# A change to a kernel

A Trainium2 kernel in raw Bass. Each change is traced through the code before it is run; then its result is given, and at the end why.

## The inputs

From the reference program:

~~~python
kernel_name = 'mk_gnn_preln_d1_gnn_r8_851e41'
_drawn_inputs = setup_inputs
def setup_inputs(seed: int=0):
    np.random.seed(seed)
    _w = jnp.asarray
    def _rec_inputs():
        import jax
        import jax.numpy as jnp
        _gk = jax.random.key(seed)
        x = -0.000202 + 1 * jax.random.normal(jax.random.fold_in(_gk, 1), (12500, 128), jnp.float32)
        src = jax.random.randint(jax.random.fold_in(_gk, 2), (200000,), 0, 12500, jnp.int32)
        dst = jnp.minimum((12500 * jax.random.uniform(jax.random.fold_in(_gk, 3), (200000,)) ** 2.0).astype(jnp.int32), 99999)
        _o = jnp.argsort(dst, stable=True)
        src = src[_o]
        dst = dst[_o]
        edge_attr_64 = 0.000155561 + 1.00019 * jax.random.normal(jax.random.fold_in(_gk, 11), (200000, 64), jnp.float32)
        return (x, src, dst, edge_attr_64)
    x, src, dst, edge_attr_64 = _rec_inputs()
    def _L0_gnn_setup():
        import jax, jax.numpy as jnp
        import numpy as np
        N_NODES, N_EDGES = (6250, 75000)
        NODE_DIM, EDGE_DIM = (128, 64)
        H, HD = (4, 32)
        key = jax.random.key(seed)
        k = jax.random.split(key, 6)
        node_features = jax.random.normal(k[0], (N_NODES, NODE_DIM), jnp.float32)
        edge_indices = jax.random.randint(k[1], (2, N_EDGES), 0, N_NODES, jnp.int32)
        edge_features = jax.random.normal(k[2], (N_EDGES, EDGE_DIM), jnp.float32)
        W_node = jax.random.normal(k[3], (H * HD, NODE_DIM), jnp.float32) / np.sqrt(NODE_DIM).astype(np.float32)
        W_edge = jax.random.normal(k[4], (H * HD, EDGE_DIM), jnp.float32) / np.sqrt(EDGE_DIM).astype(np.float32)
        a = jax.random.normal(k[5], (H, 3 * HD), jnp.float32)
        return {'node_features': node_features, 'edge_indices': edge_indices, 'edge_features': edge_features, 'W_node': W_node, 'W_edge': W_edge, 'a': a}
    _L0_gnn_all = _L0_gnn_setup()
    _L0_gnn_in = {k: v for k, v in _L0_gnn_all.items() if k in ('W_node', 'W_edge', 'a')}
    del _L0_gnn_all
    return {'x': x, 'src': src, 'dst': dst, 'edge_attr_64': edge_attr_64, 'L0_gnn_W_node': _L0_gnn_in['W_node'], 'L0_gnn_W_edge': _L0_gnn_in['W_edge'], 'L0_gnn_a': _L0_gnn_in['a']}
def setup_inputs(seed=0):
    import zlib
    import numpy as np
    out = dict(_drawn_inputs(seed))
    spreads = {}
    factors = {}
    for name, (base, spread) in spreads.items():
        noise = np.random.default_rng([zlib.crc32(name.encode()), seed]).standard_normal(out[name].shape)
        drawn = base * np.exp(spread * noise) if base else spread * noise
        out[name] = jnp.asarray(drawn.astype(out[name].dtype))
    for name, factor in factors.items():
        out[name] = (out[name] * factor).astype(out[name].dtype)
    return out
~~~

## The kernel

This version passes the check below. Parts that the changes do not touch are left out, as marked.

~~~python
import concourse.bass as bass
from concourse import mybir
from contextlib import ExitStack
N_NODES, N_EDGES, NODE_DIM, EDGE_DIM = 12500, 200000, 128, 64
HEADS, HD = 4, 32
P = 128
N_BLOCKS = -(-N_NODES // P)
N_TILES = -(-N_EDGES // P)
TB = -(-(N_TILES + N_BLOCKS - 1) // P)
NS = TB * P
G = 32
GS = G // 2
NG = NS // G
HG = HEADS * G
C = 32
NTG = -(-N_TILES // G)
AHEAD = 6
NCH = TB
LAST = GS - (NS - (N_TILES + N_BLOCKS - 1))
CG = P // G
ROW = NODE_DIM + HEADS
HC = HD + 2
ACC = HEADS * HC + 1
SPAN = 3
TROW = P + 2
RING = 32
BLK = 8
READY = 4
BATCH = 8
NB_TILES = -(-N_TILES // BLK)
BEYOND = 1024
XBUF = 4
DEEP = 4
HALF = 6
PAD_DST = 127 << 8
NODE_GROUP = 7
N_NODE_GROUPS = N_BLOCKS // NODE_GROUP
EPS = 1e-5
def gat_kernel(nc, x, src, tiles, tile_ends, ea, w_node, w_edge, a, out):
# ... lines 40 to 43 left out
    ds = bass.ds
# ... lines 45 to 50 stand in the diff
            return ctx.enter_context(nc.sbuf_tensor(name, shape, dt))
        def pb(name, shape, dt=f32):
            return ctx.enter_context(nc.psum_tensor(name, shape, dt))
        def sem(name):
            return ctx.enter_context(nc.semaphore(name))
        acc = sb("acc", [P, (N_BLOCKS + SPAN) * ACC], f32)
# ... lines 57 to 66 stand in the diff
        sel = sb("sel", [P, NCH, 2 * P], bf16)
        sel_f = sb("sel_f", [P, 2, P], f32)
        edge_t = sb("edge_t", [P, 2, HEADS, P], f32)
        src_i = sb("src_i", [P, N_TILES], i32)
        rel_s = sb("rel_s", [P, NS], bf16)
        last_s = sb("last_s", [P, NS], bf16)
        block_1h = sb("block_1h", [P, NS], bf16)
# ... lines 74 to 85 stand in the diff
        tgt_t = sb("tgt_t", [P, 3 * HEADS, P], bf16)
        tgt_slot = sb("tgt_slot", [P, 3 * HEADS, G], bf16)
        te, zs, z, arg_t, arg, enm, m = (sb(n, [P, HG], f32) for n in ("te", "zs", "z", "arg_t", "arg", "enm", "m"))
        keys, keys_t = (sb(n, [P, C], bf16) for n in ("keys", "keys_t"))
        first_eq, last_eq = (sb(n, [P, C], f32) for n in ("first_eq", "last_eq"))
        same = sb("same", [P, HG + 1], f32)
        rmax, rm1, mx, from_first, from_last = (sb(n, [P, HG], f32) for n in ("rmax", "rm1", "mx", "from_first", "from_last"))
        ends = sb("ends", [P, 2, C], f32)
        ends_t = sb("ends_t", [P, 2 * C], f32)
        ends_back, cols = (sb(n, [P, 3 * C], f32) for n in ("ends_back", "cols"))
        chunk_max, chunk_out = sb("chunk_max", [HEADS, 2 * (P + 1)], f32), sb("chunk_out", [HEADS, 3 * (P + 1)], f32)
        fcont, mfwd, mbase = (sb(n, [HEADS, P + 1], f32) for n in ("fcont", "mfwd", "mbase"))
        alpha = sb("alpha", [P, HEADS], f32)
        bank = [pb(f"bank{i}", [P, 512]) for i in range(6)]
        ps_oht = pb("ps_oht", [P, GS, P], bf16)
# ... lines 101 to 110 stand in the diff
        in_vals = N_BLOCKS * HEADS
        tgt_parts = vals_flat[:, in_vals:in_vals + 3 * N_BLOCKS * HEADS // 2].bitcast(bf16).rearrange("p (i b h) -> p i b h", i=3, h=HEADS)
# ... lines 113 to 118 stand in the diff
        def eattr_loaded(t):
            return (s_ea[t % 2], 16 * (t // 2 + 1)) if t < AHEAD else (s_ea[0], 16 * (t - AHEAD // 2 + 1))
# ... lines 121 to 124 left out
        with ExitStack() as stage:
            def ssem(name):
                return stage.enter_context(nc.semaphore(name))
            def ssb(name, shape, dt):
                return stage.enter_context(nc.sbuf_tensor(name, shape, dt))
            W = NODE_GROUP
            WP = NODE_DIM + 2 * HEADS
            WD = W * NODE_DIM
            xg, hn = ([gath_flat[:, n * WD:(n + 1) * WD].rearrange("p (w d) -> p w d", w=W) for n in ns] for ns in (range(XBUF), range(XBUF, XBUF + 2)))
# ... lines 134 to 141 stand in the diff
            n_ = {n: ssem("node_" + n) for n in node_names}
            s_x, s_rows = [ssem(f"x_loaded{q}") for q in range(XBUF)], [ssem(f"rows_stored{q}") for q in range(2)]
# ... lines 144 to 148 left out
            def tile_form(t, first):
                return home(t, first, NS // 2).bitcast(bf16).rearrange("p (c x) -> p c x", c=TB)
# ... lines 151 to 166 left out
            tile_bytes = tile_words.bitcast(u8).rearrange("p (c x b) -> p c x b", c=TB, b=4)
# ... lines 168 to 184 stand in the diff
            ps_rstd = ps_oht[:, :, :].rearrange("p s c -> p (s c)").bitcast(f32)[:, 512:512 + DEEP * W].rearrange("p (q w) -> p q w", w=W)
            ps_pair = ps_oht[:, :, :].rearrange("p s c -> p (s c)").bitcast(f32)
# ... lines 187 to 190 left out
            s_tiles, s_parts, s_last, s_diag, s_bps, s_bout = ssem("tiles_loaded"), ssem("tile_bytes_cast"), ssem("last_made"), ssem("blocks_on_diagonal"), ssem("blocks_spread"), ssem("blocks_out")
            s_slots, s_slots_out, s_brow = ssem("slots_made"), ssem("slots_out"), ssem("block_row_made")
            s_first, s_flags, s_flags_out, s_fi = ssem("first_keys_spread"), ssem("flags_made"), ssem("flags_stored"), ssem("first_ind_made")
# ... lines 194 to 204 stand in the diff
                @block_.sync
                def _(sp):
# ... lines 207 to 227 left out
                    for t in range(2):
# ... lines 229 to 234 stand in the diff
                @block_.gpsimd
                def _(pool):
# ... lines 237 to 245 left out
                    pool.iota(i_pcol, pattern=[[1, 1]], base=0, channel_multiplier=1).then_inc(s_iota, 1)
                    pool.memset(ident[:, :], 0.0).then_inc(s_id0, 1)
                    pool.wait_ge(s_id0, 1)
# ... lines 249 to 261 stand in the diff
                    for q in range(2):
                        pool.wait_ge(s_rows[q], 16 * (N_NODE_GROUPS // 2))
# ... lines 264 to 270 stand in the diff
                    step = [0]
# ... lines 272 to 432 left out
                def _(act):
# ... lines 434 to 519 left out
                    for j in range(len(JOBS)):
                        slots_out(j)
                        if j >= SPREAD_AT and j - SPREAD_AT < NQ:
# ... lines 523 to 528 stand in the diff
                    def turn(g):
# ... lines 530 to 612 left out
                    for j in range(len(JOBS)):
                        slots_of(j)
                        if j >= SPREAD_AT and j - SPREAD_AT < NQ:
                            spread(j - SPREAD_AT)
# ... lines 617 to 622 stand in the diff
        N_OUT = N_BLOCKS // OW
        ADDED = 2
        FLAT = OW * NODE_DIM
        row_half = RING * ROW
# ... lines 627 to 654 stand in the diff
                    self.n = n
# ... lines 656 to 659 left out
            BATCHES = [list(range(t, min(t + SPAN, GS))) for t in range(0, GS, SPAN)]
# ... lines 661 to 677 stand in the diff
                for n in range(NG):
                    body(Group(n), n > 0, n + 1 < NG, n + 2 < NG)
                finish(Group(NG - 1))
            with nc.Block() as block:
                @block.sync
                def _(sp):
# ... lines 684 to 753 left out
                    def finish(g):
                        sp.wait_ge(s["vals"], 2 * g.n)
# ... lines 756 to 762 stand in the diff
                def _(pool):
# ... lines 764 to 774 left out
                def _(pe):
                    T = nc.tensor
                    places = {}
                    def slot_targets(g):
# ... lines 779 to 785 stand in the diff
                        for c in range(3 * HEADS):
                            last = T.matmul(ps_tgt_slot[:, c * G:(c + 1) * G], tgt_t[0:N_BLOCKS, c, :],
                                            block_1h[0:N_BLOCKS, ds(g.n * G, G)], start=True, stop=True)
                        last.then_inc(s["tgt_slot_ps"], 1)
                    def edge_scores(t, targets_copied, turned_copied):
                        if targets_copied:
                            pe.wait_ge(s["tgt_slot"], targets_copied)
                        if turned_copied:
                            pe.wait_ge(s["edge_t"], turned_copied)
                        if t:
                            pe.wait_ge(s["edge_out"], t)
                        pe.wait_ge(*eattr_loaded(t))
                        for c in range(4):
                            last = T.matmul(ps_edge, w_eatt[:, c, :], eattr_of(t)[:, c, :], start=(c == 0), stop=(c == 3))
# ... lines 800 to 850 stand in the diff
                            last = T.transpose(ps_oht[0:N_BLOCKS, c, :], tgt_parts[:, c // HEADS, :, c % HEADS], ident_b[:, :])
                        last.then_inc(s["tgt_ps"], 1)
                        for t in range(2):
                            edge_scores(t, 0, 0)
# ... lines 855 to 864 stand in the diff
                        slot_targets(g + 1)
                    def body(g, prev, nxt, second):
# ... lines 867 to 889 stand in the diff
                    S = nc.scalar
                    def edge_scores_out(t):
                        act.wait_ge(s["edge_ps"], t + 1)
# ... lines 893 to 898 left out
                    def cast_sel(c):
                        if c:
                            act.wait_ge(s["edge_turned"], c)
                            S.copy(sel_f[:, 0, :], sel[:, c - 1, P:2 * P])
                        S.copy(sel_f[:, 1, :], sel[:, c, 0:P]).then_inc(s["sel_cast"], 1)
                    def turned_out(c):
                        act.wait_ge(s["edge_turned"], c + 1)
# ... lines 906 to 922 stand in the diff
                        act.wait_ge(s["m"], g.n + 1)
                        if not g.first:
                            act.wait_ge(s["vals"], 2 * g.n)
                        S.activation(enm[:, :], m[:, :], ACT.Exp, scale=-1.0).then_inc(s["enm"], 1)
                    def rescale_factor(g):
                        act.wait_ge(s["cols"], g.n + 1)
                        if not g.first:
# ... lines 930 to 969 stand in the diff
                    def by_head(t, inner):
                        return t.rearrange("p (h e) -> p h e", e=inner)
                    def slots(g):
                        return ds(g.n * G, G)
# ... lines 974 to 980 stand in the diff
                        V.tensor_copy(keys[:, :], rel_s[:, slots(g)]).then_inc(s["keys"], 1)
                        dve.wait_ge(s["keys"], g.n + 1)
                        V.transpose(keys_t[:, :], keys[:, :]).then_inc(s["keys_t"], 1)
                        dve.wait_ge(s["keys_t"], g.n + 1)
                        V.tensor_tensor(by_head(same[:, 0:P], C)[:, :, 1:C], keys_t[:, 1:C].unsqueeze(1).broadcast_to((P, HEADS, C - 1)),
                                        keys_t[:, 0:C - 1].unsqueeze(1).broadcast_to((P, HEADS, C - 1)), ALU.is_equal).then_inc(s["same"], 1)
                        V.tensor_tensor(first_eq[:, :], keys_t[:, :], keys_t[:, 0:1].broadcast_to((P, C)), ALU.is_equal).then_inc(s["first_eq"], 1)
                        V.tensor_tensor(last_eq[:, :], keys_t[:, :], keys_t[:, C - 1:C].broadcast_to((P, C)), ALU.is_equal).then_inc(s["last_eq"], 1)
                    def scores(g):
# ... lines 990 to 1002 left out
                        V.scalar_tensor_tensor(out=zs[:, :], in0=z[:, :], scalar=0.2, in1=z[:, :], op0=ALU.mult, op1=ALU.max).then_inc(s["lrelu"], 1)
                        dve.wait_ge(s["lrelu"], g.n + 1)
                        V.transpose(ps_att, zs[:, :]).then_inc(s["att"], 1)
# ... lines 1006 to 1014 stand in the diff
                        dve.wait_ge(s["ends"], g.n + 1)
                        V.transpose(ends_t[:, :], ends[:, :, :].rearrange("p e c -> p (e c)")).then_inc(s["ends_t"], 1)
# ... lines 1017 to 1026 left out
                        V.tensor_tensor(fcont[:, 0:P], chunk_max[:, 0:P], flag[:, 0:P], ALU.mult).then_inc(s["fcont"], 1)
# ... lines 1028 to 1049 left out
                        V.tensor_copy(chunk_max[:, P:P + 1], chunk_out[:, 2 * P:2 * P + 1]).then_inc(s["carry"], 1)
# ... lines 1051 to 1057 left out
                        V.tensor_tensor(rm1[:, :], rmax[:, :], from_first[:, :], ALU.max).then_inc(s["rm1"], 1)
# ... lines 1059 to 1068 left out
                    def half_of(t, a):
# ... lines 1070 to 1082 stand in the diff
                        V.tensor_copy(vh[:, :, :, HD], ex).then_inc(s["vals_ex"], 1)
                        dve.wait_ge(s["enm"], g.n + 1)
                        V.tensor_tensor(vh[:, :, :, HD + 1], half_of(enm[:, :], a)[:, 0:count, :],
                                        last_s[:, ds(g.n * G + a * GS, count)].unsqueeze(2).broadcast_to((P, count, HEADS)), ALU.mult).then_inc(s["vals"], 1)
                    def block_acc(b, wide=1):
                        return acc_b[:, ds(b, wide), :].rearrange("p b c -> p (b c)")
                    def window_places():
                        halves = block_row[0:1, :].rearrange("p (n j) -> p n j", j=GS)[:, :, 0:PAIRED].rearrange("p n (b i) -> p n b i", i=SPAN)
                        later = halves[:, :, :, 1:SPAN]
# ... lines 1092 to 1155 stand in the diff
            def ssb(name, shape, dt):
                return stage.enter_context(nc.sbuf_tensor(name, shape, dt))
# ... lines 1158 to 1237 left out
    ends = np.full((3, NS), PAD_DST, np.int32)
# ... lines 1239 to 1241 left out
    ends = np.ascontiguousarray(ends.reshape(3, TB, P).transpose(2, 0, 1))
# ... lines 1243 to 1255 left out
~~~

## The check

Each version is built for the chip and then run in the instruction-level simulator with its race detector on. The run must end, and the outputs must be finite and agree with the reference within bounds. A version can fail by a data race, a semaphore race, a deadlock, NaN or inf, wrong values, a read of memory that it has not written, or a refusal by the build. The simulator fills memory that was never written with NaN and refuses most reads of bytes that still belong to an earlier tile.

## Change 1, to the kernel above

~~~diff
--- before.py
+++ after.py
@@ -45,6 +45,7 @@
     table = nc.dram_tensor("node_table", [N_BLOCKS * P, ROW], f32, kind="Internal").ap()
     edge_rows = nc.dram_tensor("edge_scores", [NTG * G, HEADS * P], f32, kind="Internal").ap()
     flags = nc.dram_tensor("chunk_flags", [2, NG, P], f32, kind="Internal").ap()
+    key_rows = nc.dram_tensor("key_rows", [NS, P], bf16, kind="Internal").ap()
     ctx = ExitStack()
     with ctx:
         def sb(name, shape, dt):
@@ -57,10 +58,9 @@
         acc_b = acc[:, :].rearrange("p (b c) -> p b c", c=ACC)
         gath = sb("gath", [P, RING + 3 * GS, ROW], f32)
         ring, halves = gath[:, 0:RING, :], gath[:, RING:, :].rearrange("p (h j) r -> p h j r", h=3)
-        vals = sb("vals", [P, GS, ACC], f32)
-        onehot_b = sb("onehot_b", [P, 2, G, P], bf16)
-        onehot = sb("onehot", [P, 3, 3, P], f32)
-        onehot_t = sb("onehot_t", [P, GS, P], bf16)
+        vals = sb("vals", [P, 2, GS, ACC], f32)
+        onehot = sb("onehot", [P, 2, GS, P], f32)
+        onehot_t = sb("onehot_t", [P, G, P], bf16)
         eattr = sb("eattr", [P, 4, 4 * P], f32)
         edge_out = sb("edge_out", [G, 2, 4 * P], f32)
         edge_s = sb("edge_s", [P, 2, HEADS, P], f32)
@@ -74,12 +74,12 @@
         first_ind = sb("first_ind", [P, NG], f32)
         rows_i = sb("rows_i", [97, NS], i32)
         block_row, place_row, ready_row, reuse_row = rows_i[0:1, :], rows_i[32:33, :], rows_i[64:65, 0:READY * (NS // BATCH)], rows_i[96:97, 0:NS // BLK]
+        first_row = rows_i[96:97, NS // BLK:NS // BLK + 2 * NG * 8]
         flag_row = sb("flag_row", [HEADS, 2, 2, P + 1], f32)
         ident = sb("ident", [P, P], f32)
         ident_b = sb("ident_b", [P, P], bf16)
         iota = sb("iota", [P, 2 * P], f32)
         pcol = sb("pcol", [P, 1], f32)
-        ones = sb("ones", [HEADS, P], f32)
         zero_b = sb("zero_b", [P, P], bf16)
         w_proj = sb("w_proj", [P, NODE_DIM + 2 * HEADS], f32)
         w_eatt = sb("w_eatt", [P, 4, G], f32)
@@ -101,10 +101,9 @@
         def v3(t, cols):
             return t.rearrange("p (a c) -> p a c", c=cols)
         gath_flat = gath[:, :, :].rearrange("p s r -> p (s r)")
-        oh_flat = onehot_b[:, :, :, :].rearrange("p a s r -> p (a s r)").bitcast(f32)
+        oh_flat = onehot[:, :, :, :].rearrange("p a s r -> p (a s r)")
         ea_flat = eattr[:, :, :].rearrange("p s r -> p (s r)")
-        of_flat = onehot[:, :, :, :].rearrange("p a s r -> p (a s r)")
-        vals_flat = vals[:, :, :].rearrange("p s c -> p (s c)")
+        vals_flat = vals[:, :, :, :].rearrange("p a s c -> p (a s c)")
         third = RING * ROW + 2 * GS * ROW
         eattr_b = gath_flat[:, third:third + 16 * P].rearrange("p (c e) -> p c e", c=4)
         tgt = vals_flat[:, 0:N_BLOCKS * HEADS].rearrange("p (b h) -> p b h", h=HEADS)
@@ -113,6 +112,7 @@
         in_vals += 3 * N_BLOCKS * HEADS // 2
         s_ea = [sem(f"eattr_loaded{q}") for q in range(2)]
         s_g = [sem(f"tiles_gathered{q}") for q in range(READY)]
+        s_keys_stored = sem("key_rows_stored")
         FRONT = 2 * BLK
         def eattr_of(t):
             return eattr_b if t < AHEAD and t % 2 else eattr
@@ -134,8 +134,14 @@
             hn_t = [gath_flat[:, n * WD:(n + 1) * WD] for n in (XBUF + 2, XBUF + 3)]
             rows = oh_flat[:, 0:2 * W * WP].rearrange("p (q w r) -> p q w r", q=2, w=W)
             tres = oh_flat[:, 2 * W * WP:2 * W * WP + 2 * N_BLOCKS * HEADS].rearrange("p (a b) -> p a b", a=2)
-            mv = ssb("mv", [P, DEEP, W, 2], f32)
-            st = ssb("st", [P, 3, DEEP, W], f32)
+            in_second = [GS * ACC]
+            def second(words):
+                first = in_second[0]
+                in_second[0] += words
+                assert in_second[0] <= 2 * GS * ACC
+                return vals_flat[:, first:first + words]
+            mv = second(DEEP * W * 2).rearrange("p (q w s) -> p q w s", q=DEEP, w=W)
+            st = second(3 * DEEP * W).rearrange("p (i q w) -> p i q w", i=3, q=DEEP)
             std, rstd, shift = (st[:, i, :, :] for i in range(3))
             eps, warm = ssb("eps", [P, 1], f32), ssb("warm", [P, 1], f32)
             node_names = "bn mv std rstd rstd_ps shift hn_pool hn_dve hn_act hn_t_ps hn_t h_ps rows tgt".split()
@@ -168,17 +174,18 @@
             val_diag = tile_form(vals_flat, in_vals)
             ends_rhs, ones_f = home(vals_flat, in_vals + NS // 2, NS // BLK), home(vals_flat, in_vals + NS // 2 + NS // BLK, P)
             dst_lo, dst_hi = tile_form(gath_flat, in_gath), tile_form(oh_flat, in_oh)
-            last_tile, diag = tile_form(of_flat, 0), tile_form(ot_flat, 0)
+            last_tile, diag = tile_form(ot_flat, NS // 2), tile_form(ot_flat, 0)
             tri = home(gath_flat, in_gath + NS // 2, P // 2).bitcast(bf16)
             step1 = home(gath_flat, in_gath + NS // 2 + P // 2, 2 * P)
             i_iota, i_pcol = (home(acc, TB * TROW + a, n).bitcast(i32) for a, n in ((0, 2 * P), (2 * P, 1)))
-            ones_b, less_b = ssb("ones_b", [P, P], bf16), ssb("less_b", [P, P], bf16)
-            t13 = ssb("t13", [P, 12, TB], f32)
+            ones_b, less_b = second(P // 2).bitcast(bf16), second(P // 2).bitcast(bf16)
+            key_out = second(NS // 2).bitcast(bf16).rearrange("p (c e) -> p c e", c=TB)
+            t13 = second(12 * TB).rearrange("p (i c) -> p i c", i=12)
             span, real, cnt, tot, before, end, slot_block, block, same_block, unit, low, tile_lag = (t13[:, i, :] for i in range(12))
-            carry = ssb("carry", [P, TB + 1], f32)
-            cnt_b = ssb("cnt_b", [P, TB], bf16)
-            tile_cols = ssb("tile_cols", [P, 2, TB, NC], bf16)
-            chunk_flags = ssb("flag_cols", [P, 2, TB, 4], f32)
+            carry = second(TB + 1)
+            cnt_b = second(TB // 2 + 1).bitcast(bf16)[:, 0:TB]
+            tile_cols = second(TB * NC).bitcast(bf16).rearrange("p (q c v) -> p q c v", q=2, c=TB)
+            chunk_flags = second(2 * TB * 4).rearrange("p (e c x) -> p e c x", e=2, c=TB)
             flag_rows = edge_t[0:2 * TB, 0, :, :].rearrange("r h e -> r (h e)").rearrange("r (s x) -> r s x", x=4)
             b5 = bank[5]
             ps_cols = b5[:, 2 * P:2 * P + NC * TB]
@@ -194,11 +201,12 @@
             s_split, s_eps, s_tcols = ssem("tgt_split"), ssem("eps_made"), ssem("tile_columns_made")
             s_src, s_lag, s_lag_ps, s_lag_row = ssem("src_loaded"), ssem("tile_lags_on_diagonal"), ssem("tile_lags_spread"), ssem("tile_lag_rows_out")
             s_ones_f, s_ready = ssem("slot_ends_made"), ssem("batch_ends_offset")
+            s_key_ps, s_key_out = ssem("keys_turned"), ssem("key_rows_made")
             QUADS = [(c, min(c + 4, TB)) for c in range(0, TB, 4)]
             NQ = len(QUADS)
             SPREAD_AT = 3
             ON_DVE, ON_ACT = 3, 1
-            JOBS = [("last", 0), ("last", 1), ("flags", 0), ("rel", 0), ("last", 2), ("rel", 1), ("rel", 2), ("last", 3), ("rel", 3)]
+            JOBS = [("last", 0), ("last", 1), ("flags", 0), ("rel", 0), ("last", 2), ("rel", 1), ("rel", 2), ("rel", 3), ("last", 3)]
             LAG_BANK = bank[0:NQ]
             LAST_LAG = N_TILES - 1 - (TB - 1) * P
             with nc.Block() as block_:
@@ -229,6 +237,8 @@
                         sp.dma_start(eattr_of(t).rearrange("p c n -> p (c n)"), ea[t * P:(t + 1) * P, :]).then_inc(s_ea[t], 16)
                     sp.wait_ge(s_slots_out, JOBS.index(("flags", 0)) + 1)
                     sp.dma_start(flags.rearrange("e (c q) n -> (e c) (q n)", q=CG), flag_rows[:, :, :].rearrange("r s x -> r (s x)")).then_inc(s_flags_out, 16)
+                    sp.wait_ge(s_key_out, 2)
+                    sp.dma_start(key_rows.rearrange("(c x) e -> x c e", x=P), key_out[:, :, :]).then_inc(s_keys_stored, 16)
                     for q in range(2):
                         sp.wait_ge(s_rows[q], 16 * (N_NODE_GROUPS // 2))
                     sp.wait_ge(s_flags_out, 16)
@@ -249,13 +259,13 @@
                     pool.affine_select(out=ident[:, :], in_=ident[:, :], compare_op=ALU.not_equal, fill=1.0,
                                        base=0, pattern=[[-1, P]], channel_multiplier=1).then_inc(s_id, 1)
                     pool.memset(w_eatt[:, :, :], 0.0).then_inc(s_set, 1)
-                    small = [zero_b, ones, same, flag_row, chunk_max, chunk_out, fcont, ends, ends_back]
+                    small = [zero_b, same, flag_row, chunk_max, chunk_out, fcont, ends, ends_back]
                     cuts = [in_acc + (acc.shape[1] - in_acc) * n // 10 for n in range(11)]
                     for g in range(1, N_NODE_GROUPS):
                         normalise(g)
                         if g >= 2 and small:
                             t = small.pop()
-                            pool.memset(t.ap(), 1.0 if t is ones else 0.0).then_inc(s_set, 1)
+                            pool.memset(t.ap(), 0.0).then_inc(s_set, 1)
                         if 3 <= g < 13:
                             pool.memset(acc[:, cuts[g - 3]:cuts[g - 2]], 0.0).then_inc(s_set, 1)
                     pool.wait_ge(n_["hn_t_ps"], N_NODE_GROUPS)
@@ -264,7 +274,7 @@
                     pool.wait_ge(s_src, 16)
                     for t in range(FRONT):
                         gather(t)
-                    pool.wait_ge(s_set, 20)
+                    pool.wait_ge(s_set, 19)
                 @block_.vector
                 def _(dve):
                     V = nc.vector
@@ -523,6 +533,9 @@
                             block_row_out(j - SPREAD_AT)
                         if j == SPREAD_AT:
                             lag_rows_out()
+                    act.wait_ge(s_key_ps, 1)
+                    for c0, c1 in ((0, 8), (8, TB)):
+                        S.copy(key_out[:, c0:c1, :], ps_oht[:, c0:c1, :]).then_inc(s_key_out, 1)
                 @block_.tensor
                 def _(pe):
                     T = nc.tensor
@@ -617,6 +630,9 @@
                         if j == SPREAD_AT:
                             spread_lags()
                     pe.wait_ge(s_slots_out, len(JOBS))
+                    for c in range(TB):
+                        last = T.transpose(ps_oht[:, c, :], rel_s[:, c * P:(c + 1) * P], ident_b[:, :])
+                    last.then_inc(s_key_ps, 1)
                     pe.wait_ge(s_brow, NQ)
                     T.matmul(b5[:, 0:NG], ones_b[0:1, :], rel_s[0:1, 0:NS:G], start=True, stop=True).then_inc(s_first, 1)
         OW = 2 * NODE_GROUP
@@ -627,28 +643,30 @@
         result = [gath_flat[:, row_half + FLAT:row_half + 2 * FLAT], gath_flat[:, FLAT:2 * FLAT]]
         x_again = dict(zip(range(ADDED, N_OUT), (ea_flat[:, 0:FLAT], gath_flat[:, third:third + FLAT], gath_flat[:, 0:FLAT], oh_flat[:, 0:FLAT],
                                                  gath_flat[:, row_half:row_half + FLAT])))
-        vals_end = gath_flat[:, FLAT:FLAT + GS * ACC].rearrange("p (s c) -> p s c", c=ACC)
         x_out = x.rearrange("p (g n) -> g p n", n=FLAT)
         out_g = out.rearrange("p (g n) -> g p n", n=FLAT)
         s_again = {g: sem(f"x_again{g}") for g in x_again}
         s_copied = sem("x_copied_to_out")
         COPY_AT = [NG - 12 + 2 * n for n in range(ADDED)]
         E_BANK, SLOT_BANK, WORK_BANK = bank[0], bank[1], bank[5]
-        SUM_BANK = bank[2:5]
+        ps_pair = ps_oht[:, :, :].rearrange("p s c -> p (s c)").bitcast(f32)
+        SUM_HOME = [*bank[2:5], ps_pair[:, 0:512], ps_pair[:, 512:1024], WORK_BANK[:, 2 * P:2 * P + ACC]]
         ps_te = E_BANK[:, 0:3 * HG]
         ps_edge = SLOT_BANK[0:G, :]
         ps_turned = SLOT_BANK[:, :].rearrange("p (h s) -> p h s", h=HEADS)
         ps_tgt_slot = SLOT_BANK[:, 0:3 * HEADS * G]
-        ps_iota, ps_ex, ps_att, ps_fmax = (WORK_BANK[:, n * P:(n + 1) * P] for n in range(4))
+        ps_ex, ps_att = (WORK_BANK[:, n * P:(n + 1) * P] for n in range(2))
+        ps_iota = E_BANK[:, 3 * HG:3 * HG + P]
         with ExitStack() as stage:
             def ssem(name):
                 return stage.enter_context(nc.semaphore(name))
             s_er = [ssem(f"edge_scores_stored{q}") for q in range(2)]
             s_et = ssem("edge_rows_loaded")
             s_fl = [ssem(f"flags_loaded{r}") for r in range(2)]
-            names = ("sel_cast tgt_ps tgt_t te zs edge_ps edge_out edge_turned edge_t onehot oht_ps oht tgt_slot_ps tgt_slot scores_ps iota z lrelu att fwd rmax ends ends_t ends_row "
+            s_kl = ssem("key_rows_loaded")
+            names = ("sel_cast tgt_ps tgt_t te zs edge_ps edge_out edge_turned edge_t onehot apart oht tgt_slot_ps tgt_slot scores_ps iota z lrelu att fwd rmax ends ends_t ends_row "
                      "fcont mfwd mbase mrun cfirst ends_back cols keys keys_t same first_eq last_eq from_first rm1 from_last mx m arg_t arg "
-                     "ex enm drop carry alpha scaled vals_h vals_ex vals cast sum_ps added copied").split()
+                     "ex enm drop carry alpha scaled vals_h vals_ex vals sum_ps added copied").split()
             s = {n: ssem(n) for n in names}
             class Group:
                 def __init__(self, n):
@@ -661,17 +679,20 @@
             NB = len(BATCHES)
             PAIRED = GS // SPAN * SPAN
             s_place = ssem("places_made")
-            def weighted(g, a):
-                return vals_end if g.n + 1 == NG and a == 0 else vals
             def done_batches(g, a, b):
                 return (2 * g.n + a) * NB + b + 1
-            def row_values(g, a, engine, most):
+            def window_values(g, a):
                 values = []
                 for part in range(GS // 8):
                     _, v = nc.values_load_multi_w_load_instructions(
-                        block_row[:, ds(g.n * G + a * GS + 8 * part, 8)], engines=[engine], min_val=0,
-                        max_val=most, skip_runtime_bounds_check_because="both kinds of entries are clamped when the row is made")
+                        block_row[:, ds(g.n * G + a * GS + 8 * part, 8)], engines=[mybir.EngineType.PE], min_val=0, max_val=(SPAN - 1) * ACC,
+                        skip_runtime_bounds_check_because="both kinds of entries are clamped when the row is made")
                     values += v
+                return values
+            def first_blocks(g, a):
+                _, values = nc.values_load_multi_w_load_instructions(
+                    first_row[:, ds((2 * g.n + a) * 8, NB)], engines=[mybir.EngineType.DVE], min_val=0, max_val=N_BLOCKS,
+                    skip_runtime_bounds_check_because="the entries are copies of blocks, clamped when their row is made")
                 return values
             def iterations(eng, start, body, finish):
                 start(Group(0))
@@ -756,7 +777,7 @@
                         sp.wait_ge(s["copied"], 16 * NS)
                         for n in range(ADDED + 1, ADDED + 3):
                             sp.dma_start(x_again[n], x_out[n, :, :]).then_inc(s_again[n], 16)
-                        sp.wait_ge(s["cast"], 2 * NB * g.n)
+                        sp.wait_ge(s["sum_ps"], done_batches(g, 0, NB - 1))
                         sp.dma_start(x_again[ADDED + 3], x_out[ADDED + 3, :, :]).then_inc(s_again[ADDED + 3], 16)
                     iterations(sp, start, body, finish)
                 @block.gpsimd
@@ -779,7 +800,7 @@
                         if not g.first:
                             pe.wait_ge(s["tgt_slot"], g.n)
                             pe.wait_ge(s["edge_out"], min(g.n + AHEAD - 1, NTG))
-                            pe.wait_ge(s["edge_t"], max(g.n - 2, 0) // CG + 1)
+                            pe.wait_ge(s["edge_t"], min((g.n - 1) // CG + 1, NCH))
                         else:
                             pe.wait_ge(s["tgt_t"], 1)
                             pe.wait_ge(s["edge_out"], 2)
@@ -800,51 +821,38 @@
                         last.then_inc(s["edge_ps"], 1)
                     def turn_edges(c, targets_copied):
                         pe.wait_ge(s["tgt_slot"], targets_copied)
-                        pe.wait_ge(s["edge_out"], min(CG * c + AHEAD, NTG) if c else AHEAD - 2)
+                        pe.wait_ge(s["edge_out"], min(CG * c + AHEAD - 1, NTG) if c else AHEAD - 2)
                         pe.wait_ge(s_et, 16 * (c + 1))
                         pe.wait_ge(s["sel_cast"], c + 1)
                         for h in range(HEADS):
                             for k in range(max(c - 1, 0), c + 1):
                                 last = T.matmul(ps_turned[:, h, :], edge_s[:, k % 2, h, :], sel_f[:, k - c + 1, :], start=(k == max(c - 1, 0)), stop=(k == c))
                         last.then_inc(s["edge_turned"], 1)
-                    def onehot_transposes(g, a):
-                        pe.wait_ge(s["onehot"], g.n * 2 + a + 1)
-                        if not (g.first and a == 0):
-                            pe.wait_ge(s["oht"], g.n * 2 + a)
-                        for j in range(GS):
-                            last = T.transpose(ps_oht[:, j, :], onehot_b[:, g.r, a * GS + j, :], ident_b[:, :])
-                        last.then_inc(s["oht_ps"], 1)
-                    def target_parts(g, a):
-                        pe.wait_ge(s["oht"], g.n * 2 + a + 1)
-                        if a == 0:
-                            pe.wait_ge(s["tgt_slot"], g.n + 1)
-                            if not g.first:
-                                pe.wait_ge(s["te"], g.n)
-                            if g.n >= 2:
-                                pe.wait_ge(s["alpha"], g.n - 1)
-                        for j in range(GS):
-                            slot = a * GS + j
-                            last = T.matmul(ps_te[:, 3 * HEADS * slot:3 * HEADS * (slot + 1)], onehot_t[:, j, :], tgt_slot[:, :, slot],
+                    def target_parts(g):
+                        pe.wait_ge(s["oht"], g.n + 1)
+                        pe.wait_ge(s["tgt_slot"], g.n + 1)
+                        if not g.first:
+                            pe.wait_ge(s["te"], g.n)
+                        for slot in range(G):
+                            last = T.matmul(ps_te[:, 3 * HEADS * slot:3 * HEADS * (slot + 1)], onehot_t[:, slot, :], tgt_slot[:, :, slot],
                                             start=True, stop=True)
-                        if a == 1:
-                            last.then_inc(s["scores_ps"], 1)
+                        last.then_inc(s["scores_ps"], 1)
                     def sums(g, a, batches):
                         if 0 in batches:
                             if g.first and a == 0:
                                 pe.wait_ge(s_place, 2)
-                            places[g.n, a] = row_values(g, a, mybir.EngineType.PE, (SPAN - 1) * ACC)
+                            places[g.n, a] = window_values(g, a)
+                            pe.wait_ge(s["vals"], g.n * 2 + a + 1)
+                            pe.wait_ge(s["onehot"], g.n * 2 + a + 1)
                         for b in batches:
-                            if b == 0:
-                                pe.wait_ge(s["vals"], g.n * 2 + a + 1)
-                            pe.wait_ge(s["cast"], g.n * (2 * NB) + (a * NB + b + 1))
-                            if not (g.first and a == 0 and b < 3):
-                                pe.wait_ge(s["added"], done_batches(g, a, b - 3))
-                            into, wide = SUM_BANK[b % 3], len(BATCHES[b]) > 1
+                            if not (g.first and a == 0):
+                                pe.wait_ge(s["added"], done_batches(g, a, b - NB))
+                            into, wide = SUM_HOME[b], len(BATCHES[b]) > 1
                             if wide:
                                 T.matmul(into[:, 0:SPAN * ACC], zero_b[:, :], block_1h[:, 0:SPAN * ACC], start=True, stop=False)
                             for j in BATCHES[b]:
                                 at = into[:, ds(places[g.n, a][j], ACC)] if j % SPAN else into[:, 0:ACC]
-                                last = T.matmul(at, onehot[:, b % 3, j % 3, :], weighted(g, a)[:, j, :], start=not wide, stop=j == BATCHES[b][-1])
+                                last = T.matmul(at, onehot[:, a, j, :], vals[:, a, j, :], start=not wide, stop=j == BATCHES[b][-1])
                             last.then_inc(s["sum_ps"], 1)
                     def start(g):
                         for c in range(3 * HEADS):
@@ -855,10 +863,7 @@
                         slot_targets(g)
                         for t in range(2, AHEAD - 2):
                             edge_scores(t, 1, 0)
-                        onehot_transposes(g, 0)
-                        target_parts(g, 0)
-                        onehot_transposes(g, 1)
-                        target_parts(g, 1)
+                        target_parts(g)
                         turn_edges(0, 1)
                         for t in range(AHEAD - 2, AHEAD):
                             edge_scores(t, 1, 1)
@@ -867,23 +872,17 @@
                         if prev:
                             sums(g + -1, 1, range(3))
                         if nxt:
-                            onehot_transposes(g + 1, 0)
-                        if g.n + AHEAD < NTG:
-                            edge_scores(g.n + AHEAD, g.n + 2, g.n // CG + 1)
-                        if nxt:
-                            target_parts(g + 1, 0)
+                            target_parts(g + 1)
                         if prev:
                             sums(g + -1, 1, range(3, NB))
-                        if nxt:
-                            onehot_transposes(g + 1, 1)
+                        if g.n + AHEAD < NTG:
+                            edge_scores(g.n + AHEAD, g.n + 2, (g.n + 1) // CG + 1)
                         sums(g, 0, range(3))
-                        if nxt:
-                            target_parts(g + 1, 1)
                         if second:
                             slot_targets(g + 2)
-                        if nxt and (g.n + 1) % CG == 0:
-                            turn_edges((g.n + 1) // CG, min(g.n + 3, NG))
                         sums(g, 0, range(3, NB))
+                        if (g.n + 2) % CG == 0 and (g.n + 2) // CG < NCH:
+                            turn_edges((g.n + 2) // CG, min(g.n + 3, NG))
                     iterations(pe, start, body, lambda g: sums(g, 1, range(LAST // 3)))
                 @block.scalar
                 def _(act):
@@ -906,17 +905,18 @@
                         if c >= 2:
                             act.wait_ge(s["z"], CG * (c - 1))
                         S.copy(edge_t[:, c % 2, :, :], ps_turned).then_inc(s["edge_t"], 1)
-                    def onehot_out(g, a):
-                        act.wait_ge(s["oht_ps"], g.n * 2 + a + 1)
-                        S.copy(onehot_t[:, :, :], ps_oht[:, :, :]).then_inc(s["oht"], 1)
-                    def casts(g, a, batches):
-                        if 0 in batches:
-                            act.wait_ge(s["onehot"], g.n * 2 + a + 1)
-                        for b in batches:
-                            if not (g.first and a == 0 and b < 3):
-                                act.wait_ge(s["sum_ps"], g.n * (2 * NB) + (a * NB + b - 2))
-                            j, w = BATCHES[b][0], len(BATCHES[b])
-                            S.copy(onehot[:, b % 3, 0:w, :], onehot_b[:, g.r, a * GS + j:a * GS + j + w, :]).then_inc(s["cast"], 1)
+                    def load_keys(g):
+                        if g.first:
+                            act.wait_ge(s_keys_stored, 16)
+                        else:
+                            act.wait_ge(s["scores_ps"], g.n)
+                        act.dma_start(onehot_t[:, :, :].rearrange("p s e -> p (s e)"),
+                                      key_rows[g.n * G:(g.n + 1) * G, :].rearrange("(o s) e -> o (s e)", o=1).broadcast_to((P, G * P))).then_inc(s_kl, 16)
+                    def compare_keys(g):
+                        act.wait_ge(s_kl, 16 * (g.n + 1))
+                        S.activation(onehot_t[:, :, :], onehot_t[:, :, :], ACT.Abs, bias=pcol[:, 0:1], scale=-1.0).then_inc(s["apart"], 1)
+                        act.wait_ge(s["apart"], g.n + 1)
+                        S.activation(onehot_t[:, :, :], onehot_t[:, :, :], ACT.Relu, bias=iota[:, 1:2], scale=-1.0).then_inc(s["oht"], 1)
                     def exponentials(g):
                         act.wait_ge(s["arg"], g.n + 1)
                         S.activation(ps_ex, arg[:, :], ACT.Exp).then_inc(s["ex"], 1)
@@ -930,40 +930,35 @@
                             act.wait_ge(s["scaled"], g.n)
                         S.activation(alpha[:, :], cols[:, 2 * C:2 * C + HEADS], ACT.Exp, scale=first_ind[:, ds(g.n, 1)]).then_inc(s["alpha"], 1)
                     def start(g):
+                        load_keys(g)
                         cast_sel(0)
                         for t in range(2):
                             edge_scores_out(t)
                         targets_out(g)
                         for t in range(2, AHEAD - 2):
                             edge_scores_out(t)
-                        onehot_out(g, 0)
-                        onehot_out(g, 1)
+                        compare_keys(g)
                         turned_out(0)
+                        load_keys(g + 1)
                         for t in range(AHEAD - 2, AHEAD):
                             edge_scores_out(t)
                         targets_out(g + 1)
+                        compare_keys(g + 1)
                     def body(g, prev, nxt, second):
-                        if prev:
-                            casts(g + -1, 1, range(3))
-                        if nxt:
-                            onehot_out(g + 1, 0)
+                        if (g.n + 1) % CG == 0 and (g.n + 1) // CG < NCH:
+                            turned_out((g.n + 1) // CG)
+                        exponentials(g)
+                        rescale_factor(g)
+                        if (g.n + 2) % CG == 0 and (g.n + 2) // CG < NCH:
+                            cast_sel((g.n + 2) // CG)
+                        if second:
+                            load_keys(g + 2)
                         if g.n + AHEAD < NTG:
                             edge_scores_out(g.n + AHEAD)
-                        if prev:
-                            casts(g + -1, 1, range(3, NB))
-                        exponentials(g)
-                        casts(g, 0, range(3))
-                        rescale_factor(g)
-                        if nxt and (g.n + 2) % CG == 0 and (g.n + 2) // CG < NCH:
-                            cast_sel((g.n + 2) // CG)
-                        if nxt:
-                            onehot_out(g + 1, 1)
                         if second:
+                            compare_keys(g + 2)
                             targets_out(g + 2)
-                        if nxt and (g.n + 1) % CG == 0:
-                            turned_out((g.n + 1) // CG)
-                        casts(g, 0, range(3, NB))
-                    iterations(act, start, body, lambda g: casts(g, 1, range(LAST // 3)))
+                    iterations(act, start, body, lambda g: None)
                 @block.vector
                 def _(dve):
                     V = nc.vector
@@ -974,7 +969,7 @@
                     def make_onehot(g, a):
                         if g.first and a == 0:
                             dve.wait_ge(s["iota"], 1)
-                        V.tensor_tensor(onehot_b[:, g.r, a * GS:(a + 1) * GS, :], ps_iota.unsqueeze(1).broadcast_to((P, GS, P)),
+                        V.tensor_tensor(onehot[:, a, :, :], ps_iota.unsqueeze(1).broadcast_to((P, GS, P)),
                                         rel_s[:, ds(g.n * G + a * GS, GS)].unsqueeze(2).broadcast_to((P, GS, P)),
                                         ALU.is_equal).then_inc(s["onehot"], 1)
                     def key_flags(g):
@@ -1006,9 +1001,9 @@
                     def run_maxima(g):
                         dve.wait_ge(s["att"], g.n + 1)
                         dve.wait_ge(s["same"], g.n + 1)
-                        V.tensor_tensor_scan(ps_fmax, same[:, 0:P], ps_att, 0.0, ALU.mult, ALU.max).then_inc(s["fwd"], 1)
+                        V.tensor_tensor_scan(rm1[:, :], same[:, 0:P], ps_att, 0.0, ALU.mult, ALU.max).then_inc(s["fwd"], 1)
                         dve.wait_ge(s["fwd"], g.n + 1)
-                        V.tensor_tensor_scan(rmax[:, ::-1], same[:, P:0:-1], ps_fmax[:, ::-1], 0.0, ALU.mult, ALU.max).then_inc(s["rmax"], 1)
+                        V.tensor_tensor_scan(rmax[:, ::-1], same[:, P:0:-1], rm1[:, ::-1], 0.0, ALU.mult, ALU.max).then_inc(s["rmax"], 1)
                     def chunk_ends(g):
                         dve.wait_ge(s["rmax"], g.n + 1)
                         V.tensor_copy(ends[:, :, 0:HEADS], by_head(rmax[:, :], C)[:, :, 0:C:C - 1].rearrange("p h e -> p e h")).then_inc(s["ends"], 1)
@@ -1070,13 +1065,7 @@
                         return t.rearrange("p (h s) -> p s h", h=HEADS)[:, a * GS:(a + 1) * GS, :]
                     def weighted_rows(g, a, count=GS):
                         dve.wait_ge(s["ex"], g.n + 1)
-                        if g.n + 1 == NG:
-                            dve.wait_ge(s["vals"], g.n * 2 + a)
-                            if a == 1:
-                                dve.wait_ge(s["sum_ps"], g.n * (2 * NB))
-                        elif not (g.first and a == 0):
-                            dve.wait_ge(s["sum_ps"], g.n * (2 * NB) + a * NB)
-                        vh = weighted(g, a)[:, 0:count, 0:HEADS * HC].rearrange("p s (h c) -> p s h c", h=HEADS)
+                        vh = vals[:, a, 0:count, 0:HEADS * HC].rearrange("p s (h c) -> p s h c", h=HEADS)
                         ex = half_of(ps_ex, a)[:, 0:count, :]
                         V.tensor_tensor(vh[:, :, :, 0:HD], halves[:, (2 * g.n + a) % 3, 0:count, 0:NODE_DIM].rearrange("p s (h c) -> p s h c", h=HEADS),
                                         ex.unsqueeze(3).broadcast_to((P, count, HEADS, HD)), ALU.mult).then_inc(s["vals_h"], 1)
@@ -1092,64 +1081,65 @@
                         V.tensor_tensor(later, later, halves[:, :, :, 0:1].broadcast_to((1, NS // GS, PAIRED // SPAN, SPAN - 1)), ALU.subtract).then_inc(s_place, 1)
                         dve.wait_ge(s_place, 1)
                         V.tensor_scalar(later, later, SPAN - 1.0, float(ACC), ALU.min, ALU.mult).then_inc(s_place, 1)
-                        dve.wait_ge(s_place, 2)
-                    def rescale(g, blocks):
+                        V.tensor_copy(first_row.rearrange("p (n j) -> p n j", j=8)[:, :, 0:NB],
+                                      block_row.rearrange("p (n j) -> p n j", j=GS)[:, :, 0:GS:SPAN]).then_inc(s_place, 1)
+                        dve.wait_ge(s_place, 3)
+                    blocks = {}
+                    def rescale(g):
+                        blocks[g.n, 0] = first_blocks(g, 0)
                         dve.wait_ge(s["alpha"], g.n + 1)
                         if not g.first:
                             dve.wait_ge(s["added"], g.n * 2 * NB)
-                        a_h = block_acc(blocks[0])[:, 0:HEADS * HC].rearrange("p (h c) -> p h c", h=HEADS)
+                        a_h = block_acc(blocks[g.n, 0][0])[:, 0:HEADS * HC].rearrange("p (h c) -> p h c", h=HEADS)
                         V.tensor_tensor(a_h, a_h, alpha[:, :].unsqueeze(2).broadcast_to((P, HEADS, HC)), ALU.mult).then_inc(s["scaled"], 1)
-                    def adds(g, a, count=GS):
-                        blocks = row_values(g, a, mybir.EngineType.DVE, N_BLOCKS)
-                        if a == 0:
-                            rescale(g, blocks)
-                        for b, slots_of in enumerate(BATCHES):
-                            if slots_of[0] >= count:
-                                break
+                    def adds(g, a, batches):
+                        if a == 1 and 0 in batches:
+                            blocks[g.n, 1] = first_blocks(g, 1)
+                        for b in batches:
                             if a == 0 and b == 0:
                                 dve.wait_ge(s["scaled"], g.n + 1)
                             else:
                                 dve.wait_ge(s["added"], done_batches(g, a, b - 1))
                             dve.wait_ge(s["sum_ps"], done_batches(g, a, b))
-                            wide = SPAN if len(slots_of) > 1 else 1
-                            a_blk = block_acc(blocks[slots_of[0]], wide)
-                            V.tensor_tensor(a_blk, a_blk, SUM_BANK[b % 3][:, 0:wide * ACC], ALU.add).then_inc(s["added"], 1)
+                            wide = SPAN if len(BATCHES[b]) > 1 else 1
+                            a_blk = block_acc(blocks[g.n, a][b], wide)
+                            V.tensor_tensor(a_blk, a_blk, SUM_HOME[b][:, 0:wide * ACC], ALU.add).then_inc(s["added"], 1)
                     def start(g):
                         dve.wait_ge(s["tgt_ps"], 1)
                         V.tensor_copy(tgt_t[0:N_BLOCKS, :, :], ps_oht[0:N_BLOCKS, 0:3 * HEADS, :]).then_inc(s["tgt_t"], 1)
                         dve.wait_ge(s["tgt_t"], 1)
-                        V.memset(vals[:, :, ACC - 1], 1.0)
                         V.tensor_copy(ps_iota, iota[:, 0:P]).then_inc(s["iota"], 1)
-                        make_onehot(g, 0)
-                        make_onehot(g, 1)
-                        make_onehot(g + 1, 0)
                         window_places()
                         key_flags(g)
+                        dve.wait_ge(s_keys_stored, 16)
+                        for a in range(2):
+                            V.memset(vals[:, a, :, ACC - 1], 1.0)
                     def body(g, prev, nxt, second):
                         scores(g)
+                        if prev:
+                            adds(g + -1, 0, range(3, NB))
                         run_maxima(g)
                         chunk_ends(g)
                         chunk_chain(g)
                         chunk_back(g)
                         carry(g)
                         maxima(g)
-                        if not nxt:
-                            V.memset(vals_end[:, :, ACC - 1], 1.0)
-                            weighted_rows(g, 0)
-                            adds(g + -1, 1)
-                            weighted_rows(g, 1, LAST)
-                            adds(g, 0)
-                            return
                         if prev:
-                            adds(g + -1, 1)
+                            adds(g + -1, 1, range(3))
                         weighted_rows(g, 0)
-                        make_onehot(g + 1, 1)
-                        key_flags(g + 1)
-                        adds(g, 0)
-                        if second:
-                            make_onehot(g + 2, 0)
-                        weighted_rows(g, 1)
-                    iterations(dve, start, body, lambda g: adds(g, 1, LAST))
+                        make_onehot(g, 0)
+                        if prev:
+                            adds(g + -1, 1, range(3, NB))
+                        rescale(g)
+                        weighted_rows(g, 1, GS if nxt else LAST)
+                        make_onehot(g, 1)
+                        if nxt:
+                            key_flags(g + 1)
+                        adds(g, 0, range(3))
+                    def finish(g):
+                        adds(g, 0, range(3, NB))
+                        adds(g, 1, range(LAST // 3))
+                    iterations(dve, start, body, finish)
         with ExitStack() as stage:
             def ssem(name):
                 return stage.enter_context(nc.semaphore(name))
~~~

### Trace

1. Hunks in order.
- DRAM `key_rows` [1664,128] bf16 is added. `vals` gets two halves (4384 words), `onehot` becomes [P,2,16,P] f32, `onehot_b` goes, `onehot_t` becomes [P,32,P].
- `first_row` sits on row 96 of `rows_i`. `ones` goes.
- Flat views are remade. `second()` carves stage temporaries out of `vals` half 1. `last_tile` moves to `ot_flat`.
- SP stores `key_out`. The `s_set` total drops from 20 to 19. ACT copies the turned keys; PE makes 13 transposes.
- `SUM_HOME` names six PSUM homes, one inside `WORK_BANK`. `ps_iota` moves to bank 0. `ps_fmax` becomes `rm1`.
- PE: whole-group `target_parts`, earlier `turn_edges`. ACT: key loads, Abs and Relu, no casts. DVE: `make_onehot`, `rescale` and `adds` are reordered.

2. Constants: TB=13, NS=1664, NG=52, NTG=49, NCH=13, ACC=137, LAST=12. `BATCHES` starts at 0,3,6,9,12,15, so NB=6, matching six homes. `LAST // 3` = 4 covers exactly slots 0 to 11.

3. Do the aliased buffers fit? `oh_flat` stays 4096 words. `ot_flat` has 2048 words; `diag` takes 0:832 and `last_tile` 832:1664. In `vals`, half 0 ends its uses at 980+832+208+128=2148, below 2192. Half 1 runs 2192, +56+84, +64+64, +832, +156, +14, +7 = 3469, then 13·NC+104. NC is left out; the printed assert bounds it at 4384. `first_row` ends at 208+832=1040 of 1664. SBUF totals cannot be formed.

4. Who writes the keys? `T.transpose(ps_oht[:, c, :], rel_s[:, c*P:(c+1)*P], ...)` gives [x,c,e] = rel_s[e, 128c+x], after all nine JOBS. The copies cover c 0:8 and 8:13; SP waits `s_key_out` 2 and stores with "(c x) e -> x c e". Row s therefore holds slot s's keys. ACT waits `s_keys_stored` 16 before the first load. DVE also waits it before setting `vals[:, a, :, ACC - 1]`, so the store's source is not overwritten early. `tgt_parts`, in half 0, has been read by then through `tgt_ps`.

5. Does Abs/Relu give the same transposed one-hot? |p - key| is exact for keys 0 to 127, then relu(1 - |.|) yields 1 on equality and 0 otherwise. Large pad keys give 0 in bf16 too. `iota[:, 1:2]` serves as the value 1. The same-engine dependency is closed by `apart`, and PE waits `oht`. The writer of `iota` is in left-out lines; it is the operand already compared with `rel_s`.

6. Is `onehot_t` reused safely? `load_keys(g)` waits `scores_ps` g, the completion of `target_parts(g-1)`. For g=4 this is issued in ACT body 2 and needs `target_parts(3)` in PE body 2, which needs `oht` 4 from ACT body 1 and `te` 3 from `scores(2)`. No cycle. Only one load is ever pending on `s_kl`, so each count is met by one DMA.

7. Do the sums close? (0,0) uses six fresh homes. (0,1) batch b waits `added` b+1. DVE gives 1 to 3 at the end of body 0 and 4 to 6 after `scores(1)`. That scores call needs `target_parts(1)`, issued in PE body 0. PE in body 1 issues batches 0..2, then `target_parts(2)` with `te` 2, then 3..5. DVE's `adds(0,1,...)` follow. In the middle, (g,0,5) waits `added` 12g, reached before `rescale(g)`. At the end, `finish` adds batches 3..5 and then 0..3. The chain advances.

8. WAR on `vals` and `onehot`, whose explicit waits were removed: half 0 of g is rewritten after `adds(g-1,0,3..5)` waited `sum_ps` 12(g-1)+6; half 1 after `adds(g-1,1,3..5)` waited 12g. Both cover the last matmul reader. The final `x_again[5]` fills `oh_flat` 0:1792, inside half 0's 2048 words, after `done_batches(g,0,5)`.

9. Edge turn, c=1: it is now at PE body 2. It waits `edge_out` 9 (tile group 8, ACT body 2), `tgt_slot` 5 (ACT body 2), and `sel_cast` 2 (ACT body 2). `turned_out(1)` opens ACT body 3, and `edge_scores(9)` waits `edge_t` 2. `slot_targets(5)` waits `edge_t` 2 and `edge_out` 10, both body 3. For c=2, `turned_out` waits `z` 4, the last reader of that parity. The SP lines that raise `s_et` are left out; the data for chunk 1 ends at tile group 7, already produced.

10. Places: PE waits `s_place` 2; the third increment is a copy that only reads `block_row`, at columns j=0,3..15, which the two in-place operations do not alter (`later` skips each triple's first, and 15 lies beyond PAIRED). DVE waits 3 before loading `first_row`. `(2g+a)*8` plus 6 stays in range.

11. `rm1` as the forward scan: written, waited by `fwd`, read reversed into `rmax`; it is rewritten later in the chain behind `rmax`. The scan operands start at partition 0, one from PSUM, which is legal. `rescale(g)` still precedes `adds(g,0)` and waits `added` 12g. `alpha` waits `scaled` g, and `enm` waits `vals` 2g.

12. Banks: does PE meet DVE in one bank? `SUM_HOME[5]` is `WORK_BANK` 256:393. (g,0,5) needs only `vals` and `onehot` 2g+1 and `added` 12g, while DVE may be in `weighted_rows(g,1)` reading `ps_ex` at 0:128 of that bank. Likewise `ps_iota` in bank 0 is read by `make_onehot(g,0)` while `target_parts(g+1)`, held only by `te` and `oht`, can write bank 0. The byte ranges are disjoint: 384 columns of scores against 384:512, and 256:393 against 0:256. The Trainium skill's PSUM page says such same-bank, same-quadrant overlap raises `PSUM_COLLISION` on the chip, whichever columns are touched. On hardware this is a real hazard.

13. Would the check see it? The passing code keeps `ps_rstd` with `q=DEEP`, four rotating slots in one bank, which suggests that byte overlap rather than bank overlap is what gets refused; its deciding waits are left out, so this stays open. `start=True` clears bits only, not data, so `ps_iota` and `ps_ex` survive the neighbouring matmuls. Values stay right.

14. Weighing: data flow, counts and aliases close on the printed lines. The riskiest new accesses are batch 5 in `WORK_BANK` and `ps_iota` in bank 0, possible bank conflicts on many schedules. For byte-level reuse, the closing line is `pe.wait_ge(s["added"], done_batches(g, a, b - NB))`. The forecast is a narrow pass, with a bank conflict as the main alternative.

Verdict before the run: it passes the check (chance of passing: 57 in 100).

### Result

The version failed with a data race.

~~~text
PsumBankConflict: PSUM bank conflict (core 0): PE WRITE(bank0) and the earlier DVE WRITE(bank0) both use PSUM bank 0, partitions 0-31, and nothing orders them: the earlier instruction is DVE instruction #394 and engine PE is only synchronized with DVE instructions through #393.
Prior Instruction I-47930 : DVE TensorCopy wait:S[tgt_t]>=1 out=[dt.float32@bank0_set+384:[[512, 128], [1, 128]]] in=[dt.float32@iota_set:[[256, 128], [1, 128]]]  update:S[iota]++1
Current Instruction I-32676 :  PE Matmult wait:S[tgt_slot]>=1 out=[dt.float32@bank0_set:[[512, 128], [1, 12]]] in=[dt.bfloat16@tgt_slot_set:[[384, 128], [32, 12]], dt.bfloat16@onehot_t_set:[[4096, 128], [1, 128]]] start_tensor_calc=True stop_tensor_calc=True tile_size=(128, 128) tile_position=(0, 0) 
~~~

## Trying a fix

Step 12 found it. Message: PE's score `Matmult` in bank 0 waits only `tgt_slot` 1 and knows DVE through #393; #394 copies `ps_iota` to `bank0_set+384`. The repair separates engines: `ps_iota` returns to `WORK_BANK`; batch 5, the same slip there, shares `bank[4]`, ordered by `added`.

~~~diff
--- before.py
+++ after.py
@@ -651,11 +651,10 @@
         E_BANK, SLOT_BANK, WORK_BANK = bank[0], bank[1], bank[5]
         ps_pair = ps_oht[:, :, :].rearrange("p s c -> p (s c)").bitcast(f32)
-        SUM_HOME = [*bank[2:5], ps_pair[:, 0:512], ps_pair[:, 512:1024], WORK_BANK[:, 2 * P:2 * P + ACC]]
+        SUM_HOME = [*bank[2:5], ps_pair[:, 0:512], ps_pair[:, 512:1024], bank[4]]
         ps_te = E_BANK[:, 0:3 * HG]
         ps_edge = SLOT_BANK[0:G, :]
         ps_turned = SLOT_BANK[:, :].rearrange("p (h s) -> p h s", h=HEADS)
         ps_tgt_slot = SLOT_BANK[:, 0:3 * HEADS * G]
-        ps_ex, ps_att = (WORK_BANK[:, n * P:(n + 1) * P] for n in range(2))
-        ps_iota = E_BANK[:, 3 * HG:3 * HG + P]
+        ps_ex, ps_att, ps_iota = (WORK_BANK[:, n * P:(n + 1) * P] for n in range(3))
         with ExitStack() as stage:
             def ssem(name):
@@ -846,6 +845,6 @@
                             pe.wait_ge(s["onehot"], g.n * 2 + a + 1)
                         for b in batches:
-                            if not (g.first and a == 0):
-                                pe.wait_ge(s["added"], done_batches(g, a, b - NB))
+                            if not (g.first and a == 0 and b < NB - 1):
+                                pe.wait_ge(s["added"], done_batches(g, a, b - (SPAN if b in (2, NB - 1) else NB)))
                             into, wide = SUM_HOME[b], len(BATCHES[b]) > 1
                             if wide:
~~~

Bank 0 then holds only scores, guarded by `te`, and bank 5 only DVE and ACT operands, guarded by `arg` and `ex`. Batches 2 and 5 alternate in `bank[4]`, each three `added` counts behind. The new waits could deadlock, but DVE reaches (g,0,2) at the end of body g and (g,0,5) just after `scores(g + 1)`, whose target parts are already issued. SP and Pool waits in left-out lines could still hide a second fault. Chance of passing: 72 in 100.

The patched version passed the check.

The pass confirms that `ps_iota` no longer meets PE in bank 0; it was not run on a chip. The patch cures the fault. It gives up batch 5's own home: batches 2 and 5 now wait on each other's `added`. The batch 5 hunk was never tested alone. "waits only `tgt_slot` 1" is false of the code: `target_parts` also waits on `oht`, which does not cover the `ps_iota` copy.

## Why change 1 failed

The rule is in the message and matches the Trainium skill's PSUM page: order accesses by bank and quadrant, not by address. Before the change `ps_iota` lay in `WORK_BANK`, which PE did not write in this stage, and `oht` followed DVE's `onehot` through `oht_ps`. Now `oht` comes from ACT's key loads, Abs and Relu.

A chip could be harmed too: `make_onehot(g, 0)` reads `ps_iota` while `target_parts(g + 1)` may write bank 0. The page gives `PSUM_COLLISION`, error 1004 and wrong read data for such an overlap.

The trace in hindsight. Step 12 found the right bank and the shared use of it, in the steady state rather than at the startup copy. Its "held only by `te` and `oht`" left out `tgt_slot`, on which `target_parts` also waits; ACT raises that count in its body before `exponentials(g)`, so it does not order `make_onehot(g, 0)` and the overlap stands. Step 13 left open whether the check would refuse it, but leaned the wrong way: "which suggests that byte overlap rather than bank overlap is what gets refused". That was inferred from `ps_rstd`, whose deciding waits step 13 itself called left out. "Values stay right" was unproved for a chip, since the PSUM page reports wrong data for colliding reads.

Step 12's second fault, the sixth home in `WORK_BANK` beside `ps_ex`, was well grounded, though no run reached it. The patched version removes it by placing batch 5 in `bank[4]`.

Step 14 named the bank conflict as the main alternative, yet closed on a wait for byte reuse of the sum homes, which does not order the startup copy of `ps_iota`.

To carry over. When a change moves a PSUM operand into a bank that another engine reads or writes, or replaces the producer of a semaphore that carried an order indirectly, check that every cross-engine pair on that bank and quadrant is ordered, whatever columns they use.
